# Transformer block: decayed linear attention, quantised expert layer, gated packed-weight FFN

A Trainium2 kernel in raw Bass, and a series of changes to it. Each change is traced through the code, then its result is given.

The kernel takes four batches of 512 tokens through three phases: attention over 16 chunks of 128 tokens, a dequantising phase that expands packed FFN weights, and a gated FFN over 11 inner tiles per batch. A quantised expert layer runs beside the other work, placed by `EXPERT0_STEPS` for batch 0 and by `EXPERT_STEPS` for later batches. Each engine has its own instruction stream, and hand-written semaphores order them. Attention uses PSUM banks 0 to 5 and the expert banks 6 and 7; for each bank a `full` and a `drained` count say which use it holds. The float32 projections and scores are built from a high part and a low part in three matmul passes.

## The inputs

The reference program's inputs, by name, type and shape:

~~~text
x: float32 [4, 512, 512]
fside_BxS2xS2_0: float32 [4, 512, 512]
ctx_1024: float32 [4, 512, 256]
L0_attn_Wq: float32 [512, 512]
L0_attn_Wk: float32 [512, 512]
L0_attn_Wv: float32 [512, 512]
L0_attn_Wo: float32 [512, 512]
L0_attn_rms_w: float32 [512]
L0_ffn_gate_up_packed: int32 [2816, 64]
L0_ffn_gate_up_scales: float16 [4, 2816]
L0_ffn_down_packed: int32 [512, 176]
L0_ffn_down_scales: float16 [11, 512]
~~~

## The kernel

This version passes the check below. Parts that the changes do not touch are left out, as marked.

~~~python
from contextlib import ExitStack
import numpy as np
import concourse.bass as bass
from concourse import mybir
ALU = mybir.AluOpType
ACT = mybir.ActivationFunctionType
AX = mybir.AxisListType
F32 = mybir.dt.float32
F32R = mybir.dt.float32r
F16 = mybir.dt.float16
BF16 = mybir.dt.bfloat16
U16 = mybir.dt.uint16
F8 = mybir.dt.float8e4
P = 128
B, T, E = 4, 512, 512
NC = T // P
NK = E // P
H, D = 16, 32
HG = P // D
NG = H // HG
ROT = D // 4
EPS = 1e-5
TABLE = {}
# ... lines 24 to 28 left out
TABLE_W = _at
# ... lines 30 to 39 left out
    def put(name, a):
        lo, hi = TABLE[name]
        table[:, lo:hi] = a.reshape(P, hi - lo)
# ... lines 43 to 56 left out
def token_moments(nc, dve, stats, mv, mom_done, i, var_done):
    even_mean, even_m2, odd_mean, odd_m2 = (stats[:, :, n] for n in (1, 2, 4, 5))
    nc.vector.tensor_tensor(mv[:, 2, :], even_mean, odd_mean, ALU.add).then_inc(mom_done, 1)
    nc.vector.tensor_tensor(mv[:, 3, :], even_mean, odd_mean, ALU.subtract).then_inc(mom_done, 1)
    nc.vector.tensor_tensor(mv[:, 4, :], even_m2, odd_m2, ALU.add).then_inc(mom_done, 1)
    dve.wait_ge(mom_done, i * 4 + 3)
    nc.vector.tensor_scalar(mv[:, 0, :], mv[:, 2, :], 0.5, None, ALU.mult)
# ... lines 64 to 67 left out
I = 1408
NI = I // P
GU_TILES = 2 * NI
WORD = 8
HALF = T // 2
KH = HALF // P
GU_HALVES, DN_HALVES = E // 4, I // 4
HALVES = GU_TILES * GU_HALVES + NK * DN_HALVES
VALUES_W = HALVES * 4 // 4
SCALES = (NK * GU_TILES, NI * NK)
SHARED_W = VALUES_W + sum(SCALES)
def scale_columns_of(shared):
    return shared[:, VALUES_W:SHARED_W]
QMAX = 127.0
Q_EPS = 1e-6
FFN_EPS = 1e-6
ROUND = 1.5 * 2.0 ** 23
EXPERT_USES = (["x_colmax", "w_colmax", "x_rows", "w_rows"] + [f"xq{k}" for k in range(NK)]
               + [f"wq{k}" for k in range(NK)] + ["w_scale"] + [f"gate_up{c}" for c in range(NC)]
               + ["a_colmax", "v_colmax", "a_rows", "v_rows"] + [f"aq{k}" for k in range(KH)]
               + [f"vq{k}" for k in range(KH)] + ["v_scale"] + [f"y{c}" for c in range(NC)] + ["x2T2", "x2T3"])
USES = len(EXPERT_USES) // 2
EXPERT_STEPS = {"w_maxima": 0, "w_maxima2": 1, "x_maxima": 3, "x_maxima2": 3, "columns": 4, "ratio": 4, "root": 4, "smooth": 5, "rows": 5, "scale_x": 6,
                "max_x": 7, "scale_w": 7, "max_w": 8, "round_x": 8, "clip_x": 8, "round_w": 9, "clip_w": 9, "xq01": 11,
                "xq23": 12, "wq01": 13, "wq23": 14, "w_scale": 15, "v_maxima": 16, "products01": 16, "rescale01": 16, "products23": 17, "rescale23": 17,
                "silu": 18, "gate": 18, "a_maxima": 19, "columns2": 19, "ratio2": 20, "root2": 20, "smooth2": 20,
                "rows2": 21, "scale_a": 21, "scale_v": 22, "max_a": 22, "max_v": 23, "round_a": 23, "clip_a": 23,
                "round_v": 24, "clip_v": 24, "aq": 25, "vq": 26, "v_scale": 26, "y01": 27, "rescale_y01": 27, "add01": 27, "y23": 28, "rescale_y23": 28, "add23": 28, "sum01": 28,
                "sum23": 29, "e_root": 29, "shift": 29, "normalise": 30}
OUTPUT_STEPS = {"rms": 0, "residual": 1, "moments": 14, "root": 15, "output": 17}
SPLIT = 7
assert max(OUTPUT_STEPS.values()) < 3 * SPLIT
LINKS = 14
QUAD = 4
def weight_pieces():
# ... lines 103 to 109 left out
PIECES = weight_pieces()
class Expert:
# ... lines 112 to 129 left out
    def bank(self, use):
        return self.ps[6 + EXPERT_USES.index(use) % 2]
    def wait_full(self, eng, b, use):
        n = EXPERT_USES.index(use)
        eng.wait_ge(self.full[n % 2], b * USES + n // 2 + 1)
    def wait_drained(self, eng, b, use):
        n = EXPERT_USES.index(use)
        eng.wait_ge(self.drained[n % 2], b * USES + n // 2 + 1)
    def start_use(self, pe, b, use):
        n = EXPERT_USES.index(use)
        if not isinstance(b, int) or b * USES + n // 2 > 0:
            pe.wait_ge(self.drained[n % 2], b * USES + n // 2)
        return self.full[n % 2]
    def drain_sem(self, use):
        return self.drained[EXPERT_USES.index(use) % 2]
# ... lines 145 to 230 left out
    def vector_steps(self, dve):
# ... lines 232 to 264 left out
        def scale_columns(b, use, src, width):
            self.wait_full(dve, b, use)
            for c in range(NC):
                step = nc.vector.tensor_tensor(act_s[:, c, 0:width] if use[0] in "xa" else src[:, c, 0:width],
                                               src[:, c, 0:width], self.bank(use)[:, 0:width], ALU.mult)
            step.then_inc(self.drain_sem(use), 1)
        def row_scale(b, use, src, width, slot):
# ... lines 272 to 281 left out
            nc.vector.reciprocal(small[:, slot + 2, :], small[:, slot + 1, :]).then_inc(self.inv_ready, 1)
        def w_maxima(b, columns):
            dve.wait_ge(self.w_in, (b + 1) * 16)
            column_max(w, columns, act_s[:, 1, :])
        def x_maxima(b, columns):
            if isinstance(b, int) and b == 0:
                dve.wait_ge(self.x1_done, NC)
            else:
                dve.wait_ge(self.x1_in, b * 16)
            column_max(xb, columns, act_s[:, 0, :])
        def v_maxima(b):
            dve.wait_ge(self.v_in, (b + 1) * 16)
            column_max(v, left, w[:, 0, HALF:E])
        def a_maxima(b):
            dve.wait_ge(self.gated, b + 1)
            column_max(act_s, left, act_s[:, 0, HALF:E])
        def rescale(b, prefix, chunks):
            self.wait_drained(dve, b, "w_scale" if prefix == "gate_up" else "v_scale")
            for c in chunks:
                use = f"{prefix}{c}"
                self.wait_full(dve, b, use)
                nc.vector.scalar_tensor_tensor(act_s[:, c, :], self.bank(use)[:, :], small[:, 7, c:c + 1],
                                               scale_row[:, :], ALU.mult, ALU.mult).then_inc(self.drain_sem(use), 1)
        def sums(b, chunks):
            for c in chunks:
                dve.wait_ge(self.summed, b * NC + c + 1)
                step = nc.vector.bn_stats(stats[:, c, :], xb[:, c, :])
            if c == NC - 1:
                then_wait(b, step)
                token_moments(nc, dve, stats, mv, self.mom, b, self.e_var)
        def shift(b):
            nonlocal linked
            dve.wait_ge(self.e_root, b + 1)
            then_wait(b, nc.vector.reciprocal(small[:, 13, :], small[:, 12, :]))
            nc.vector.scalar_tensor_tensor(small[:, 14, :], mv[:, 0, :], -1.0, small[:, 13, :], ALU.mult, ALU.mult)\
# ... lines 317 to 346 left out
    def tensor_steps(self, pe):
# ... lines 348 to 397 left out
        def products_second(b):
            self.wait_drained(pe, b, f"vq{KH - 2}")
            self.wait_drained(pe, b, f"vq{KH - 1}")
            integer_products(b, "y", KH, (0, 1))
        return {
# ... lines 403 to 419 left out
SHARE_HALVES = HALVES // B
WORD_LOADS = 3
CHUNKS = B * NC
SCORE_BANKS = (0, 1, 2, 5)
BANK_OF = {"qT": 0, "s0": 0, "v": 0, "kT": 1, "s1": 1, "attn": 1, "q": 2, "s2": 2, "k": 3, "kv": 3, "ss": 3, "y": 4,
           "s3": 5, "xT": 5}
def attention_order():
    yield from (("xT", 0), ("q", 0), ("k", 0), ("xT", 1), ("v", 0))
    for n in range(CHUNKS):
        yield from (("qT", n), ("kT", n), ("q", n + 1), ("k", n + 1), ("s0", n), ("s1", n), ("s2", n), ("s3", n))
        if n % NC < NC - 1:
            yield ("kv", n)
        yield from (("v", n + 1), ("attn", n), ("xT", n + 2), ("y", n), ("ss", n))
ATTENTION_USE = {}
_turns = [0] * 6
for _use in attention_order():
    if _use[1] < CHUNKS:
        ATTENTION_USE[_use] = (BANK_OF[_use[0]], _turns[BANK_OF[_use[0]]])
        _turns[BANK_OF[_use[0]]] += 1
EXPERT0_STEPS = {"w_maxima": (1, 2), "w_maxima2": (2, 2), "x_maxima": (4, 2), "x_maxima2": (5, 0), "columns": (5, 0), "ratio": (5, 1), "root": (5, 2),
                 "smooth": (5, 2), "rows": (5, 2), "scale_x": (6, 0), "max_x": (6, 2), "scale_w": (7, 0),
                 "round_x": (7, 0), "max_w": (7, 2), "clip_x": (8, 0), "xq01": (8, 0), "xq23": (8, 1),
                 "round_w": (8, 2), "clip_w": (9, 0), "wq01": (9, 0), "wq23": (9, 1), "w_scale": (9, 2),
                 "v_maxima": (10, 0), "products01": (10, 1), "rescale01": (10, 2), "products23": (11, 0),
                 "rescale23": (11, 1), "silu": (11, 2), "gate": (12, 0), "a_maxima": (12, 0), "columns2": (12, 0),
                 "ratio2": (12, 1), "root2": (12, 2), "smooth2": (12, 2), "rows2": (12, 2), "scale_a": (13, 0),
                 "max_a": (13, 0), "scale_v": (13, 1), "max_v": (13, 2), "round_a": (13, 2), "clip_a": (14, 0),
                 "round_v": (14, 0), "aq": (14, 0), "clip_v": (14, 1), "vq": (14, 2), "v_scale": (14, 2),
                 "y01": (15, 0), "rescale_y01": (15, 1), "y23": (15, 1), "add01": (15, 1), "rescale_y23": (15, 1),
                 "sum01": (15, 2), "add23": (15, 2), "sum23": (15, 2), "e_root": (15, 2), "shift": (15, 2),
                 "normalise": (15, 2)}
def attention_phase(nc, sem, a, memory, expert, x1):
    x, w_q, w_k, w_v, w_o, rms_w = (a[name] for name in ("x", "L0_attn_Wq", "L0_attn_Wk", "L0_attn_Wv", "L0_attn_Wo",
                                                         "L0_attn_rms_w"))
    table, masks = a["table"], a["masks"]
    shared, ident_ones, raw, xb, ps = (memory[name] for name in ("shared", "ident_ones", "raw", "xb", "ps"))
    with ExitStack() as ctx:
        def sb(name, shape, dt=F32):
            return ctx.enter_context(nc.sbuf_tensor(name, shape, dt))
# ... lines 459 to 490 left out
        def const(name):
            return tab[:, TABLE[name][0] - 2 * P:TABLE[name][1] - 2 * P]
        ident, ones = ident_ones[:, 0, :], ident_ones[:, 1, :]
        sq_halves = sq[:, :, :].rearrange("p g t -> p (g t)").bitcast(F16)
        scale_rows = sq_halves[:, 0:2 * P].rearrange("p (m n) -> p m n", m=2)
        ident16 = sq_halves[:, 2 * P:3 * P]
        tab_in, mask_in, wqkv_in, wo_in = (sem("tab_in"), sem("mask_in"), [sem(f"w{n}_in") for n in "qkv"],
                                           sem("wo_in"))
        x_loaded = [sem("x_even_loaded"), sem("x_odd_loaded")]
        z_first_loaded, z_loaded = sem("z_first_loaded"), sem("z_loaded")
        x1_first_stored, x1_stored = sem("x1_first_stored"), sem("x1_stored")
        words_in, bits_done, values_done = sem("words_in"), sem("bits_done"), sem("values_done")
        packed = sem("packed")
# ... lines 504 to 521 left out
        def sum_of(b):
            return xb if b == 0 else z
        def bank(u, n):
            return ps[ATTENTION_USE[u, n][0]]
        def in_groups(u, n):
            return bank(u, n)[:, :].rearrange("p (g t) -> p g t", g=NG)
        def wait_full(eng, u, n):
            m, at = ATTENTION_USE[u, n]
            eng.wait_ge(full[m], at + 1)
        def wait_drained(eng, u, n):
            m, at = ATTENTION_USE[u, n]
            eng.wait_ge(drained[m], at + 1)
        def drain_sem(u, n):
            return drained[ATTENTION_USE[u, n][0]]
        def state_ready(eng, n):
            b, c = divmod(n, NC)
            if c == 0:
                wait_drained(eng, "kv", n)
            else:
                eng.wait_ge(kv_done, b * (NC - 2) + c)
        def beside(steps, n, part):
            for name, place in EXPERT0_STEPS.items():
                if place == (n, part) and name in steps:
                    steps[name](0)
        gu_words = a["L0_ffn_gate_up_packed"].rearrange("(t p) w -> p t w", p=P).bitcast(U16)
        dn_words = a["L0_ffn_down_packed"].rearrange("(t p) w -> p t w", p=P).bitcast(U16)
        def packed_words(b):
            parts = []
            lo, hi = b * SHARE_HALVES, (b + 1) * SHARE_HALVES
            while lo < hi:
                in_gu = lo < GU_TILES * GU_HALVES
                base, row = (0, GU_HALVES) if in_gu else (GU_TILES * GU_HALVES, DN_HALVES)
                t, w = divmod(lo - base, row)
                whole = (min(hi, GU_TILES * GU_HALVES) - lo) // row if in_gu and w == 0 else 0
                tiles, width = (whole, row) if whole else (1, min(hi - lo, row - w))
                parts.append((gu_words if in_gu else dn_words, t, w, tiles, width))
                lo += tiles * width
            while len(parts) < WORD_LOADS:
                n = max(range(len(parts)), key=lambda m: parts[m][3])
                words, t, w, tiles, width = parts[n]
                parts[n:n + 1] = [(words, t, w, tiles // 2, width), (words, t + tiles // 2, w, tiles - tiles // 2, width)]
            assert len(parts) == WORD_LOADS
            loads, at = [], 0
            for words, t, w, tiles, width in parts:
                dst = halves[:, at:at + tiles * width].rearrange("p (t w) -> p t w", w=width)
                loads.append((dst, words[:, t:t + tiles, w:w + width]))
                at += tiles * width
            return loads
        block = ctx.enter_context(nc.Block())
        @block.sync
        def _(sp):
            def load_x(n):
                sp.dma_start(x_in[:, n % 2, :], x_v[n // NC][:, n % NC, :]).then_inc(x_loaded[n % 2], 16)
            def load_z(b, first):
                part = slice(0, 1) if first else slice(1, NC)
                sp.dma_start(sum_of(b)[:, part, :], x_v[b][:, part, :])\
                    .then_inc(z_first_loaded if first else z_loaded, 16)
            def store_x1(b, first):
                part, done = (slice(0, 1), 1) if first else (slice(1, NC), NC)
                sp.wait_ge(x1_done, b * NC + done)
                sp.dma_start(x1_v[b][:, part, :], z[:, part, :]).then_inc(x1_first_stored if first else x1_stored, 16)
            def load_words(b):
                for dst, src in packed_words(b):
                    sp.dma_start(dst, src).then_inc(words_in, 16)
            load_x(0)
            sp.dma_start(ident_ones[:, :, :], table[:, 0:2 * P].rearrange("p (m n) -> p m n", m=2))\
                .then_inc(ident_in, 16)
            sp.dma_start(raw[:, 1], w_k.rearrange("(k p) n -> p k n", p=P)).then_inc(wqkv_in[1], 16)
            gu_rows, dn_rows = scale_rows[0:SCALES[0], 0, :], scale_rows[0:SCALES[1], 1, :]
            sp.dma_start(gu_rows, a["L0_ffn_gate_up_scales"].rearrange("g (t p) -> (g t) p", p=P)).then_inc(scales_in, 16)
            sp.dma_start(dn_rows, a["L0_ffn_down_scales"].rearrange("g (t p) -> (g t) p", p=P)).then_inc(scales_in, 16)
            sp.dma_start(tab[:, :], table[:, 2 * P:TABLE_W]).then_inc(tab_in, 16)
            load_x(1)
            sp.dma_start(mask[:, :, :, :], masks.rearrange("p (j g c) -> p j g c", j=HG, g=NG)).then_inc(mask_in, 16)
            load_words(0)
            sp.wait_ge(w_ready, 4 * NK)
            load_z(0, True)
            load_z(0, False)
            load_z(1, True)
            load_z(1, False)
            sp.dma_start(expert.w[:, :, :], w_rows[0]).then_inc(expert.w_in, 16)
            for n in range(CHUNKS):
                b, c = divmod(n, NC)
                if n + 2 < CHUNKS:
                    wait_full(sp, "xT", n)
                    load_x(n + 2)
                if c == 0 and b >= 2:
# ... lines 609 to 617 left out
                if n == EXPERT0_STEPS["wq23"][0]:
                    expert.wait_full(sp, 0, f"wq{NK - 1}")
                    sp.dma_start(expert.v, v_rows[0]).then_inc(expert.v_in, 16)
            for first in (True, False):
                store_x1(B - 1, first)
            sp.wait_ge(x1_first_stored, (B - 1) * 16)
            sp.wait_ge(x1_stored, (B - 1) * 16)
        @block.scalar
        def _(act):
            steps = expert.scalar_steps(act)
            act.dma_start(raw[:, 0], w_q.rearrange("(k p) n -> p k n", p=P)).then_inc(wqkv_in[0], 16)
            act.dma_start(raw[:, 2], w_v.rearrange("(k p) n -> p k n", p=P)).then_inc(wqkv_in[2], 16)
            act.dma_start(raw[:, 3], w_o.rearrange("(k p) n -> p k n", p=P)).then_inc(wo_in, 16)
            act.dma_start(rms_col[:, :], rms_w.rearrange("(k p) -> p k", p=P), allow_slow_non_contiguous=True)\
                .then_inc(wo_in, 16)
            def weight_hi(n):
                for k in range(NK):
                    if n < 3:
                        act.wait_ge(wqkv_in[n], 16)
                    else:
                        act.wait_ge(wo_scaled, k + 1)
                    dst = wqkv_hi[:, n, k, :] if n < 3 else wo_hi[:, k, :]
                    nc.scalar.activation(dst, raw[:, n, k, :], ACT.Copy).then_inc(w_hi, 1)
            def x_hi(n):
                wait_full(act, "xT", n)
                nc.scalar.activation(xT_hi[:, n % 2], in_groups("xT", n), ACT.Copy).then_inc(xT_hi_done, 1)
            def projected(n, p):
                u = "qkv"[p]
                wait_full(act, u, n)
                nc.scalar.activation(qkv[:, n % 2, p * E:(p + 1) * E], bank(u, n)[:, :], ACT.Copy)\
                    .then_inc(drain_sem(u, n), 1)
# ... lines 649 to 659 left out
            def x1_of(b):
                act.wait_ge(ln_shift, b + 1)
                for c in range(NC):
                    nc.scalar.activation(sum_of(b)[:, c, :], sum_of(b)[:, c, :], ACT.Identity, bias=ln[:, 2, c:c + 1],
                                         scale=ln[:, 1, c:c + 1]).then_inc(x1_done, 1)
            def chunk(n):
                b, c = divmod(n, NC)
                wait_full(act, "kT", n)
                nc.scalar.activation(kT_hi[:, :, :], in_groups("kT", n), ACT.Copy).then_inc(kT_hi_done, 1)
                wait_full(act, "qT", n)
                nc.scalar.activation(qT_hi[:, :, :], in_groups("qT", n), ACT.Copy).then_inc(qT_hi_done, 1)
                if n + 1 < CHUNKS:
                    projected(n + 1, 0)
                    projected(n + 1, 1)
                if c == 0 and b > 0:
                    ln_root_of(b - 1)
                beside(steps, n, 0)
                if c == 0 and b > 0:
                    x1_of(b - 1)
                beside(steps, n, 1)
                wait_full(act, "attn", n)
                nc.scalar.activation(o_hi[:, :, :], in_groups("attn", n), ACT.Copy).then_inc(o_hi_done, 1)
                act.wait_ge(o_lo_done, n + 1)
                nc.scalar.activation(sq[:, :, :], in_groups("attn", n), ACT.Square).then_inc(drain_sem("attn", n), 1)
                if n + 1 < CHUNKS:
                    projected(n + 1, 2)
                if n + 2 < CHUNKS:
                    x_hi(n + 2)
                scale_values(n)
                beside(steps, n, 2)
                wait_full(act, "ss", n)
                nc.scalar.activation(rms[:, 0, c:c + 1], bank("ss", n)[:, 0:1], ACT.Sqrt, bias=eps,
                                     scale=1.0 / E).then_inc(drain_sem("ss", n), 1)
            x_hi(0)
            weight_hi(0)
            weight_hi(1)
            projected(0, 0)
            weight_hi(2)
            projected(0, 1)
            x_hi(1)
            projected(0, 2)
            weight_hi(3)
            act.wait_ge(ident_in, 16)
            nc.scalar.activation(ident16, ident, ACT.Copy).then_inc(ident16_set, 1)
            act.wait_ge(scale_ps, 2)
            nc.scalar.activation(scale_columns_of(shared), ps[6][:, 0:sum(SCALES)], ACT.Copy).then_inc(cols_set, 1)
            act.wait_ge(expert.biases_set, 4)
            for n in range(CHUNKS):
# ... lines 708 to 711 left out
        def _(pool):
            steps = expert.pool_steps(pool)
            def rotate(n):
# ... lines 715 to 723 left out
                pool.wait_ge(rot_a, 4 * (n + 1))
                nc.gpsimd.tensor_tensor(x1v, rot[:, 0], rot[:, 1], ALU.add).then_inc(rot_done, 1)
                nc.gpsimd.tensor_tensor(x2v, rot[:, 2], rot[:, 3], ALU.subtract).then_inc(rot_done, 1)
                pool.wait_ge(rot_done, 2 * (n + 1))
# ... lines 728 to 806 left out
            def chunk(n):
                b, c = divmod(n, NC)
                dve.wait_ge(kT_hi_done, n + 1)
                nc.vector.tensor_tensor(kT_lo[:, :, :], in_groups("kT", n), kT_hi[:, :, :].bitcast(F32),
                                        ALU.subtract).then_inc(drain_sem("kT", n), 1)
                dve.wait_ge(qT_hi_done, n + 1)
                step = nc.vector.tensor_tensor(qT_lo[:, :, :], in_groups("qT", n), qT_hi[:, :, :].bitcast(F32),
                                               ALU.subtract)
                if c > 0:
                    step = nc.vector.tensor_tensor(qdT[:, :, :], in_groups("qT", n),
                                                   const("q_decay").rearrange("p (g t) -> p g t", g=NG), ALU.mult)
                step.then_inc(drain_sem("qT", n), 1)
                if n > 0:
                    residual_of(n - 1)
                if c == 0 and b > 0:
                    moments_of(b - 1)
                beside(steps, n, 0)
                for j in range(HG):
                    wait_full(dve, f"s{j}", n)
                    nc.vector.tensor_tensor(masked[:, j], in_groups(f"s{j}", n), mask[:, j], ALU.mult)\
                        .then_inc(drain_sem(f"s{j}", n), 1)
                if c < NC - 1:
                    wait_full(dve, "kv", n)
                    state = kv[:, c % 2]
                    nc.vector.tensor_tensor(state, in_groups("kv", n),
                                            const("block_mask").unsqueeze(1).broadcast_to([P, NG, P]),
                                            ALU.mult).then_inc(drain_sem("kv", n), 1)
                if c == 0 and b > 0:
                    scale_and_shift_of(b - 1)
                beside(steps, n, 1)
                dve.wait_ge(o_hi_done, n + 1)
                nc.vector.tensor_tensor(o_lo[:, :, :], in_groups("attn", n), o_hi[:, :, :].bitcast(F32),
                                        ALU.subtract).then_inc(o_lo_done, 1)
                decode(n)
                if n + 2 < CHUNKS:
                    x_lo(n + 2)
                beside(steps, n, 2)
# ... lines 844 to 862 left out
        def _(pe):
            steps = expert.tensor_steps(pe)
            def passes(lh, ll, rh, rl):
                return (lh, rl), (lh, rh), (ll, rh)
            def start_use(u, n):
                m, at = ATTENTION_USE[u, n]
                if at > 0:
                    pe.wait_ge(drained[m], at)
                return full[m]
            def transpose_x(n):
                pe.wait_ge(x_loaded[n % 2], (n // 2 + 1) * 16)
                filled = start_use("xT", n)
                for k in range(NK):
                    last = nc.tensor.transpose(bank("xT", n)[:, k * P:(k + 1) * P], x_in[:, n % 2, k * P:(k + 1) * P],
                                               ident)
                last.then_inc(filled, 1)
            def project(n, p, ks=range(NK)):
                u = "qkv"[p]
                if ks[0] == 0:
                    start_use(u, n)
                    wait_drained(pe, "xT", n)
                for k in ks:
                    for m, (lhs, rhs) in enumerate(passes(xT_hi[:, n % 2, k, :], xT_lo[:, n % 2, k, :],
                                                          wqkv_hi[:, p, k, :], wqkv_lo[:, p, k, :])):
                        last = nc.tensor.matmul(bank(u, n)[:, :], lhs, rhs, start=(k == 0 and m == 0),
                                                stop=(k == NK - 1 and m == 2))
                if ks[-1] == NK - 1:
                    last.then_inc(full[BANK_OF[u]], 1)
            def chunk(n):
                c = n % NC
                pe.wait_ge(rot_done, 2 * (n + 1))
                for p, u in enumerate(("qT", "kT")):
                    filled = start_use(u, n)
                    for g in range(NG):
                        step = nc.tensor.transpose(bank(u, n)[:, g * P:(g + 1) * P],
                                                   qkv[:, n % 2, p * E + g * P:p * E + (g + 1) * P], ident)
                    step.then_inc(filled, 1)
                if n + 1 < CHUNKS:
                    project(n + 1, 0)
                    project(n + 1, 1)
                beside(steps, n, 0)
                wait_drained(pe, "qT", n)
                wait_drained(pe, "kT", n)
                filled = [start_use(f"s{j}", n) for j in range(HG)]
                for g in range(NG):
                    for m, (k_part, q_part) in enumerate(((kT_hi, qT_lo), (kT_hi, qT_hi), (kT_lo, qT_hi))):
                        for j in range(HG):
# ... lines 910 to 912 left out
                            if g == NG - 1 and m == 2:
                                step.then_inc(filled[j], 1)
                wait_drained(pe, "v", n)
                if c < NC - 1:
                    pe.wait_ge(kd_done, n // NC * (NC - 1) + c + 1)
                    filled = start_use("kv", n)
                    for g in range(NG):
                        step = nc.tensor.matmul(bank("kv", n)[:, g * P:(g + 1) * P], kd[:, n % 2, g * P:(g + 1) * P],
                                                qkv[:, n % 2, 2 * E + g * P:2 * E + (g + 1) * P], start=True, stop=True)
                    step.then_inc(filled, 1)
                if n + 1 < CHUNKS:
                    project(n + 1, 2, range(0, NK // 2))
# ... lines 925 to 934 left out
                for g in range(NG):
                    for j in range(HG):
                        h = g * HG + j
                        step = nc.tensor.matmul(out[j * D:(j + 1) * D, g * P:(g + 1) * P],
                                                qkv[:, n % 2, 2 * E + h * D:2 * E + (h + 1) * D],
                                                masked[:, j, g, :], start=(c == 0 and g == 0), stop=True,
                                                skip_group_check=True)
                step.then_inc(filled, 1)
                if n + 1 < CHUNKS:
                    project(n + 1, 2, range(NK // 2, NK))
                if n + 2 < CHUNKS:
                    transpose_x(n + 2)
                pe.wait_ge(o_lo_done, n + 1)
                filled = start_use("y", n)
                for k in range(NK):
                    for m, (lhs, rhs) in enumerate(passes(o_hi[:, k, :], o_lo[:, k, :], wo_hi[:, k, :], wo_lo[:, k, :])):
                        step = nc.tensor.matmul(bank("y", n)[:, :], lhs, rhs, start=(k == 0 and m == 0),
                                                stop=(k == NK - 1 and m == 2))
                step.then_inc(filled, 1)
                pe.wait_ge(sq_summed, n + 1)
                filled = start_use("ss", n)
                nc.tensor.matmul(bank("ss", n)[:, 0:1], sq[:, 0, :], ones[:, 0:1], start=True, stop=True)\
                    .then_inc(filled, 1)
                beside(steps, n, 2)
            pe.wait_ge(ident_in, 16)
            transpose_x(0)
            for p in range(3):
                pe.wait_ge(w_ready, (p + 1) * NK)
                project(0, p)
                if p == 1:
                    transpose_x(1)
            pe.wait_ge(ident16_set, 1)
            pe.wait_ge(scales_in, 32)
            at = 0
            for m, n in enumerate(SCALES):
                nc.tensor.matmul(ps[6][:, at:at + n], scale_rows[0:n, m, :], ident16[0:n, 0:n],
                                 start=True, stop=True).then_inc(scale_ps, 1)
                at += n
            pe.wait_ge(cols_set, 1)
            pe.wait_ge(w_ready, 4 * NK)
            for n in range(CHUNKS):
                chunk(n)
BUILDERS = ("pool", "act", "pool", "pool", "pool", "pool", "pool")
DIAGS = 8
DIAG_LEAD = 5
def weight_phase(nc, sem, memory, expert, weights, x1, a, x2_v, x2_stored):
# ... lines 981 to 986 left out
    with nc.sbuf_tensor("scale_diag", [P, DIAGS, QUAD, P], F16) as scale_diag, nc.Block() as block:
        def builder(m):
            return BUILDERS[m % len(BUILDERS)]
        def diag_free(eng, m):
            if m >= DIAGS:
                eng.wait_ge(w_ps, m - DIAGS + 1)
        def parts(m):
            name, k, col, n = PIECES[m][0:4]
# ... lines 995 to 997 left out
        def _(sp):
            sp.dma_start(x2_v[0], expert.xb[:, :, :]).then_inc(x2_stored, 16)
            sp.dma_start(expert.w[:, :, :], w_rows[1]).then_inc(expert.w_in, 16)
        @block.gpsimd
        def _(pool):
            for m, (_, _, _, n, _, _, col) in enumerate(PIECES):
                if builder(m) == "pool":
                    diag_free(pool, m)
                    nc.gpsimd.tensor_tensor(scale_diag[:, m % DIAGS, 0:n], ident.unsqueeze(1).broadcast_to([P, n, P]),
                                            scale_cols[:, col:col + n].unsqueeze(2).broadcast_to([P, n, P]),
                                            ALU.mult).then_inc(diag_by["pool"], 1)
# ... lines 1009 to 1026 left out
        def _(dve):
            for m in range(len(PIECES)):
                psum, hi, lo = parts(m)
                dve.wait_ge(w_hi_done, m + 1)
                nc.vector.tensor_tensor(lo, psum, hi.bitcast(F32), ALU.subtract).then_inc(w_lo_done, 1)
        @block.tensor
        def _(pe):
            for m, (_, _, _, n, start, stride, _) in enumerate(PIECES):
                pe.wait_ge(diag_by[builder(m)], sum(builder(i) == builder(m) for i in range(m + 1)))
                if m >= len(ps):
                    pe.wait_ge(w_lo_done, m - len(ps) + 1)
                for t in range(n):
                    last = nc.tensor.matmul(ps[m % len(ps)][:, t * P:(t + 1) * P],
                                            values[:, start + t * stride:start + t * stride + P],
                                            scale_diag[:, m % DIAGS, t, :], start=True, stop=True)
                last.then_inc(w_ps, 1)
def ffn_phase(nc, sem, memory, expert, weights, x1, a, x2_v, x2_stored, out):
    ident, ps, xb, w, v, biases = expert.ident, expert.ps, expert.xb, expert.w, expert.v, expert.biases
    wgu_hi, wgu_lo, wdn_hi, wdn_lo = weights
    with ExitStack() as ctx:
        def sb(name, shape, dt=F32):
            return ctx.enter_context(nc.sbuf_tensor(name, shape, dt))
# ... lines 1049 to 1067 left out
        def place(expert_steps, output_steps, b, wanted, output):
            def run(at):
                for places, steps, of, wants in ((OUTPUT_STEPS, output_steps, b - 1, output),
                                                 (EXPERT_STEPS, expert_steps, b + 1, wanted)):
                    for name, where in places.items():
                        if wants and where == at and name in steps:
                            steps[name](of)
            return run
# ... lines 1076 to 1102 left out
        def _(act):
            steps = expert.scalar_steps(act)
            def hidden_hi(b, it):
                act.wait_ge(h_done, b * NI + it + 1)
                if it >= 2:
                    act.wait_ge(down_read, b * (NI - 1) + it - 1)
                nc.scalar.activation(h_hi[:, it % 2, :], silu[:, it % 2, :], ACT.Copy).then_inc(h_hi_done, 1)
            def inner_tile(b, it, beside):
                act.wait_ge(gate_ps, b * NI + it + 1)
                if it >= 2:
                    act.wait_ge(h_lo_done, b * NI + it - 1)
                nc.scalar.activation(silu[:, it % 2, :], ps[4][:, :], ACT.Silu).then_inc(silu_done, 1)
                beside(3 * it)
                hidden_hi(b, it)
                beside(3 * it + 1)
                beside(3 * it + 2)
            def squares(b):
                for c in range(NC):
                    act.wait_ge(y_ps, b * NC + c + 1)
                    if c > 0:
                        act.wait_ge(y_sq, b * NC + c)
                    nc.scalar.activation(silu[:, 0, :], ps[c][:, :], ACT.Square, accum_out=f_small[:, 0, c:c + 1])\
                        .then_inc(y_sq, 1)
            def rms_root(b):
                act.wait_ge(y_sq, (b + 1) * NC)
                nc.scalar.activation(f_small[:, 1, :], f_small[:, 0, :], ACT.Sqrt, bias=ffn_eps, scale=1.0 / E)\
                    .then_inc(f_root, 1)
            def out_root(b):
                act.wait_ge(f_var, b + 1)
                nc.scalar.activation(f_small[:, 3, :], f_mv[:, 1, :], ACT.Sqrt, bias=ln_eps, scale=1.0 / E)\
                    .then_inc(f_ln_root, 1)
            def split_x2T(b):
                for k in range(NK):
                    act.wait_ge(x2T_ps, b * NK + k + 1)
                    nc.scalar.activation(x2T_hi[:, k, :], ps[4 + k][:, :], ACT.Copy).then_inc(x2T_hi_done, 1)
            output_steps = {"rms": rms_root, "root": out_root}
            def tiles(b, its, expert=True, output=False):
                for it in its:
                    inner_tile(b, it, place(steps, output_steps, b, expert, output))
            def to_next_batch(i, last):
                tiles(i, range(SPLIT, NI))
                squares(i)
                split_x2T(i + 1)
                tiles(i + 1, range(SPLIT), expert=not last, output=True)
            split_x2T(0)
            tiles(0, range(SPLIT))
            with act.Fori(0, B - 2) as i:
                to_next_batch(i, False)
            to_next_batch(B - 2, True)
            tiles(B - 1, range(SPLIT, NI), expert=False)
            squares(B - 1)
            rms_root(B - 1)
            out_root(B - 1)
        @block.gpsimd
        def _(pool):
            steps = expert.pool_steps(pool)
            def expert_of(b):
                for name in EXPERT_STEPS:
                    if name in steps:
                        steps[name](b)
            for b in range(1, B):
                expert_of(b)
        @block.vector
        def _(dve):
            dve.sem_inc(f_z, 1)
            steps = expert.vector_steps(dve)
            def hidden_lo(b, it):
                dve.wait_ge(h_hi_done, b * NI + it + 1)
                nc.vector.tensor_tensor(h_lo[:, it % 2, :], silu[:, it % 2, :], h_hi[:, it % 2, :].bitcast(F32),
                                        ALU.subtract).then_inc(h_lo_done, 1)
            def split_x2T(b):
                for k in range(NK):
                    dve.wait_ge(x2T_hi_done, b * NK + k + 1)
                    step = nc.vector.tensor_tensor(x2T_lo[:, k, :], ps[4 + k][:, :], x2T_hi[:, k, :].bitcast(F32),
                                                   ALU.subtract)
                    step.then_inc(x2T_lo_done, 1)
                    if k >= 2:
                        dve.sem_inc(expert.drain_sem(f"x2T{k}"), 1)
            def inner_tile(b, it, beside):
                beside(3 * it)
                dve.wait_ge(silu_done, b * NI + it + 1)
                dve.wait_ge(up_ps, b * NI + it + 1)
                nc.vector.tensor_tensor(silu[:, it % 2, :], ps[5][:, :], silu[:, it % 2, :], ALU.mult)\
                    .then_inc(h_done, 1)
                hidden_lo(b, it)
                beside(3 * it + 1)
                beside(3 * it + 2)
# ... lines 1190 to 1211 left out
            def tiles(b, its, expert=True, output=False):
                for it in its:
                    inner_tile(b, it, place(steps, output_steps, b, expert, output))
            def to_next_batch(i, last):
                tiles(i, range(SPLIT, NI))
                split_x2T(i + 1)
                tiles(i + 1, range(SPLIT), expert=not last, output=True)
# ... lines 1219 to 1228 left out
        def _(pe):
            steps = expert.tensor_steps(pe)
            def passes(*terms):
                return [p for lh, ll, rh, rl in terms for p in ((lh, rl), (lh, rh), (ll, rh))]
            def hidden(b, it, half, dst):
                cols = slice(half * I + it * P, half * I + (it + 1) * P)
                for k in range(NK):
# ... lines 1236 to 1242 left out
            def down(b, it):
                pe.wait_ge(h_lo_done, b * NI + it + 1)
                for c in range(NC):
# ... lines 1246 to 1249 left out
                                                stop=(it == NI - 1 and n == 2))
                    if it == NI - 1:
                        last.then_inc(y_ps, 1)
                if it < NI - 1:
                    last.then_inc(down_read, 1)
            def transpose_x2(b):
                pe.wait_ge(x2_done, (b + 1) * NC)
                for k in range(NK):
                    if k >= 2:
                        filled = expert.start_use(pe, b, f"x2T{k}")
                    for c in range(NC):
                        last = nc.tensor.transpose(ps[4 + k][:, c * P:(c + 1) * P], xb[:, c, k * P:(k + 1) * P],
                                                   ident)
                    last.then_inc(x2T_ps, 1)
                    if k >= 2:
                        pe.sem_inc(filled, 1)
            def inner_tile(b, it, beside):
                if it > 0:
                    pe.wait_ge(silu_done, b * NI + it)
                hidden(b, it, 0, ps[4]).then_inc(gate_ps, 1)
                beside(3 * it)
                if it > 0:
                    pe.wait_ge(h_done, b * NI + it)
                hidden(b, it, 1, ps[5]).then_inc(up_ps, 1)
                beside(3 * it + 1)
                if it == 1:
                    pe.wait_ge(f_z, b * NC + 1)
                if it > 0:
                    down(b, it - 1)
                beside(3 * it + 2)
            def tiles(b, its, expert=True):
                for it in its:
                    inner_tile(b, it, place(steps, {}, b, expert, False))
            def to_next_batch(i, last):
                tiles(i, range(SPLIT, NI))
                down(i, NI - 1)
                transpose_x2(i + 1)
                tiles(i + 1, range(SPLIT), expert=not last)
# ... lines 1288 to 1294 left out
def build(nc, a, x1, x2, out):
    with ExitStack() as ctx:
        def sem(name):
            return ctx.enter_context(nc.semaphore(name))
        def sb(name, shape, dt=F32):
            return ctx.enter_context(nc.sbuf_tensor(name, shape, dt))
        memory = {}
        for_weights = ctx.enter_context(ExitStack())
        memory["shared"] = for_weights.enter_context(nc.sbuf_tensor("shared", [P, SHARED_W], F32, side="right"))[:, :]
# ... lines 1304 to 1312 left out
        memory["ps"] = [ctx.enter_context(nc.psum_tensor(f"ps{n}", [P, 512], F32)) for n in range(8)]
# ... lines 1314 to 1321 left out
_INS = ['x', 'fside_BxS2xS2_0', 'ctx_1024', 'L0_attn_Wq', 'L0_attn_Wk', 'L0_attn_Wv', 'L0_attn_Wo', 'L0_attn_rms_w',
        'L0_ffn_gate_up_packed', 'L0_ffn_gate_up_scales', 'L0_ffn_down_packed', 'L0_ffn_down_scales']
def kernel(**inputs):
# ... lines 1325 to 1333 left out
    for name, a in given.items():
        arrays[f"in_{name}_dram"] = a
        args[name] = nc.dram_tensor(f"in_{name}_dram", a.shape, _mybir.dt.from_np(a.dtype), kind="ExternalInput").ap()
    x1 = nc.dram_tensor("x1_dram", (B, T, E), _mybir.dt.float32, kind="Internal").ap()
    x2 = nc.dram_tensor("x2_dram", (B, T, E), _mybir.dt.float32, kind="Internal").ap()
    out = nc.dram_tensor("out_0_dram", (B, T, E), _mybir.dt.float32, kind="ExternalOutput").ap()
# ... lines 1340 to 1343 left out
~~~

## The check

Each version is built for the chip and then run in the instruction-level simulator with its race detector on. The run must end, and the outputs must be finite and agree with the reference within bounds. A version can fail by a data race (a PSUM bank conflict among them), a semaphore race, a deadlock, NaN or inf, wrong values, a read of memory that it has not written, or a refusal by the build. The simulator fills memory that was never written with NaN and refuses most reads of bytes that still belong to an earlier tile.

## Change 1, to the kernel above

~~~diff
--- before.py
+++ after.py
@@ -888,8 +888,20 @@
                                                 stop=(k == NK - 1 and m == 2))
                 if ks[-1] == NK - 1:
                     last.then_inc(full[BANK_OF[u]], 1)
+            def scale_columns():
+                pe.wait_ge(ident16_set, 1)
+                pe.wait_ge(scales_in, 32)
+                at = 0
+                for m, n in enumerate(SCALES):
+                    nc.tensor.matmul(ps[6][:, at:at + n], scale_rows[0:n, m, :], ident16[0:n, 0:n],
+                                     start=True, stop=True).then_inc(scale_ps, 1)
+                    at += n
             def chunk(n):
                 c = n % NC
+                if n == 0:
+                    project(1, 0)
+                    scale_columns()
+                    project(1, 1)
                 pe.wait_ge(rot_done, 2 * (n + 1))
                 for p, u in enumerate(("qT", "kT")):
                     filled = start_use(u, n)
@@ -897,7 +909,7 @@
                         step = nc.tensor.transpose(bank(u, n)[:, g * P:(g + 1) * P],
                                                    qkv[:, n % 2, p * E + g * P:p * E + (g + 1) * P], ident)
                     step.then_inc(filled, 1)
-                if n + 1 < CHUNKS:
+                if 0 < n < CHUNKS - 1:
                     project(n + 1, 0)
                     project(n + 1, 1)
                 beside(steps, n, 0)
~~~

The tensor engine's `chunk(0)` now runs `project(1, 0)`, a new `scale_columns()` and `project(1, 1)` before its transposes, while the scale matmuls ahead of the chunk loop stay. Two things are to be checked: whether every write to `ps[6]` and read of `scale_rows` and `ident16` is ordered against the scalar engine's accesses, and whether the moved projections keep the bank turns in `ATTENTION_USE`.

The prologue's loop over `SCALES` raises `scale_ps` to 2. The scalar engine reads `ps[6]` after `act.wait_ge(scale_ps, 2)` and then raises `cols_set`. The tensor engine passes `pe.wait_ge(cols_set, 1)` before `chunk(0)`, so the second pair of matmuls overwrites `ps[6]` only after that read; `scale_ps` ends at 4, which the one wait accepts. `scale_rows` and `ident16` are views of `sq`, next written by `ACT.Square` after `wait_full(act, "attn", n)`. The matmuls that raise that count stand later in `chunk(0)`, and the Trainium skill's TensorE page has matmuls complete in program order, so the reads are over.

`q` 1 has turn 1 in bank 2 and `k` 1 turn 1 in bank 3, while the transposes `qT` and `kT` use banks 0 and 1. Each bank's sequence is unchanged. `start_use` asks for one drain per bank, from `projected(0, 0)` and `projected(0, 1)` in the scalar prologue. The tensor engine first awaits the second drain of bank 2 at `s2`, after the transposes. `0 < n < CHUNKS - 1` skips chunks 0 and 15, so every projection runs once.

Verdict: it passes the check.

Result: the version passed the check.

## Change 2, on top of change 1

~~~diff
--- before.py
+++ after.py
@@ -424,9 +424,12 @@
 BANK_OF = {"qT": 0, "s0": 0, "v": 0, "kT": 1, "s1": 1, "attn": 1, "q": 2, "s2": 2, "k": 3, "kv": 3, "ss": 3, "y": 4,
            "s3": 5, "xT": 5}
 def attention_order():
-    yield from (("xT", 0), ("q", 0), ("k", 0), ("xT", 1), ("v", 0))
+    yield from (("xT", 0), ("q", 0), ("k", 0), ("xT", 1), ("v", 0), ("q", 1), ("k", 1))
     for n in range(CHUNKS):
-        yield from (("qT", n), ("kT", n), ("q", n + 1), ("k", n + 1), ("s0", n), ("s1", n), ("s2", n), ("s3", n))
+        yield from (("qT", n), ("kT", n))
+        if n > 0:
+            yield from (("q", n + 1), ("k", n + 1))
+        yield from (("s0", n), ("s1", n), ("s2", n), ("s3", n))
         if n % NC < NC - 1:
             yield ("kv", n)
         yield from (("v", n + 1), ("attn", n), ("xT", n + 2), ("y", n), ("ss", n))
@@ -494,7 +497,7 @@
         sq_halves = sq[:, :, :].rearrange("p g t -> p (g t)").bitcast(F16)
         scale_rows = sq_halves[:, 0:2 * P].rearrange("p (m n) -> p m n", m=2)
         ident16 = sq_halves[:, 2 * P:3 * P]
-        tab_in, mask_in, wqkv_in, wo_in = (sem("tab_in"), sem("mask_in"), [sem(f"w{n}_in") for n in "qkv"],
+        tab_in, mask_in, wqkv_in, wo_in = (sem("tab_in"), sem("mask_in"), [[sem(f"w{n}_in_{m}") for m in range(2)] for n in "qkv"],
                                            sem("wo_in"))
         x_loaded = [sem("x_even_loaded"), sem("x_odd_loaded")]
         z_first_loaded, z_loaded = sem("z_first_loaded"), sem("z_loaded")
@@ -543,6 +546,9 @@
             for name, place in EXPERT0_STEPS.items():
                 if place == (n, part) and name in steps:
                     steps[name](0)
+        def load_half(eng, n, weight, half):
+            ks = slice(half * KH, (half + 1) * KH)
+            eng.dma_start(raw[:, n, ks], weight.rearrange("(k p) n -> p k n", p=P)[:, ks]).then_inc(wqkv_in[n][half], 16)
         gu_words = a["L0_ffn_gate_up_packed"].rearrange("(t p) w -> p t w", p=P).bitcast(U16)
         dn_words = a["L0_ffn_down_packed"].rearrange("(t p) w -> p t w", p=P).bitcast(U16)
         def packed_words(b):
@@ -584,15 +590,14 @@
                 for dst, src in packed_words(b):
                     sp.dma_start(dst, src).then_inc(words_in, 16)
             load_x(0)
-            sp.dma_start(ident_ones[:, :, :], table[:, 0:2 * P].rearrange("p (m n) -> p m n", m=2))\
-                .then_inc(ident_in, 16)
-            sp.dma_start(raw[:, 1], w_k.rearrange("(k p) n -> p k n", p=P)).then_inc(wqkv_in[1], 16)
+            load_half(sp, 0, w_q, 0)
+            load_half(sp, 1, w_k, 0)
+            sp.dma_start(tab[:, :], table[:, 2 * P:TABLE_W]).then_inc(tab_in, 16)
+            load_half(sp, 2, w_v, 0)
+            sp.dma_start(mask[:, :, :, :], masks.rearrange("p (j g c) -> p j g c", j=HG, g=NG)).then_inc(mask_in, 16)
             gu_rows, dn_rows = scale_rows[0:SCALES[0], 0, :], scale_rows[0:SCALES[1], 1, :]
             sp.dma_start(gu_rows, a["L0_ffn_gate_up_scales"].rearrange("g (t p) -> (g t) p", p=P)).then_inc(scales_in, 16)
             sp.dma_start(dn_rows, a["L0_ffn_down_scales"].rearrange("g (t p) -> (g t) p", p=P)).then_inc(scales_in, 16)
-            sp.dma_start(tab[:, :], table[:, 2 * P:TABLE_W]).then_inc(tab_in, 16)
-            load_x(1)
-            sp.dma_start(mask[:, :, :, :], masks.rearrange("p (j g c) -> p j g c", j=HG, g=NG)).then_inc(mask_in, 16)
             load_words(0)
             sp.wait_ge(w_ready, 4 * NK)
             load_z(0, True)
@@ -625,15 +630,19 @@
         @block.scalar
         def _(act):
             steps = expert.scalar_steps(act)
-            act.dma_start(raw[:, 0], w_q.rearrange("(k p) n -> p k n", p=P)).then_inc(wqkv_in[0], 16)
-            act.dma_start(raw[:, 2], w_v.rearrange("(k p) n -> p k n", p=P)).then_inc(wqkv_in[2], 16)
+            act.dma_start(ident_ones[:, :, :], table[:, 0:2 * P].rearrange("p (m n) -> p m n", m=2))\
+                .then_inc(ident_in, 16)
+            load_half(act, 0, w_q, 1)
+            load_half(act, 1, w_k, 1)
+            act.dma_start(x_in[:, 1, :], x_v[0][:, 1, :]).then_inc(x_loaded[1], 16)
+            load_half(act, 2, w_v, 1)
             act.dma_start(raw[:, 3], w_o.rearrange("(k p) n -> p k n", p=P)).then_inc(wo_in, 16)
             act.dma_start(rms_col[:, :], rms_w.rearrange("(k p) -> p k", p=P), allow_slow_non_contiguous=True)\
                 .then_inc(wo_in, 16)
             def weight_hi(n):
                 for k in range(NK):
                     if n < 3:
-                        act.wait_ge(wqkv_in[n], 16)
+                        act.wait_ge(wqkv_in[n][k // KH], 16)
                     else:
                         act.wait_ge(wo_scaled, k + 1)
                     dst = wqkv_hi[:, n, k, :] if n < 3 else wo_hi[:, k, :]
@@ -664,11 +673,14 @@
                                          scale=ln[:, 1, c:c + 1]).then_inc(x1_done, 1)
             def chunk(n):
                 b, c = divmod(n, NC)
+                if n == 0:
+                    projected(1, 0)
+                    projected(1, 1)
                 wait_full(act, "kT", n)
                 nc.scalar.activation(kT_hi[:, :, :], in_groups("kT", n), ACT.Copy).then_inc(kT_hi_done, 1)
                 wait_full(act, "qT", n)
                 nc.scalar.activation(qT_hi[:, :, :], in_groups("qT", n), ACT.Copy).then_inc(qT_hi_done, 1)
-                if n + 1 < CHUNKS:
+                if 0 < n < CHUNKS - 1:
                     projected(n + 1, 0)
                     projected(n + 1, 1)
                 if c == 0 and b > 0:
@@ -693,8 +705,8 @@
             x_hi(0)
             weight_hi(0)
             weight_hi(1)
+            weight_hi(2)
             projected(0, 0)
-            weight_hi(2)
             projected(0, 1)
             x_hi(1)
             projected(0, 2)
@@ -956,6 +968,9 @@
                     project(n + 1, 2, range(NK // 2, NK))
                 if n + 2 < CHUNKS:
                     transpose_x(n + 2)
+                if n == 0:
+                    pe.wait_ge(cols_set, 1)
+                    pe.wait_ge(w_ready, 4 * NK)
                 pe.wait_ge(o_lo_done, n + 1)
                 filled = start_use("y", n)
                 for k in range(NK):
@@ -975,15 +990,6 @@
                 project(0, p)
                 if p == 1:
                     transpose_x(1)
-            pe.wait_ge(ident16_set, 1)
-            pe.wait_ge(scales_in, 32)
-            at = 0
-            for m, n in enumerate(SCALES):
-                nc.tensor.matmul(ps[6][:, at:at + n], scale_rows[0:n, m, :], ident16[0:n, 0:n],
-                                 start=True, stop=True).then_inc(scale_ps, 1)
-                at += n
-            pe.wait_ge(cols_set, 1)
-            pe.wait_ge(w_ready, 4 * NK)
             for n in range(CHUNKS):
                 chunk(n)
 BUILDERS = ("pool", "act", "pool", "pool", "pool", "pool", "pool")
~~~

The change splits the q, k and v weight loads into halves over two queues, reorders the opening loads and projections, and leaves the scale matmuls to `scale_columns` inside `chunk(0)`. Two things are to be checked: whether the waits on `ident16_set`, `scale_ps` and `cols_set` can all be met in the new engine orders, and whether each `raw` half is read only after its own `wqkv_in` semaphore.

On the scalar engine `ident16_set` follows `projected(0, 2)` and `weight_hi(3)`. Its bank waits up to there are for `xT` 0 and 1 and for `q`, `k` and `v` 0, all filled in the tensor prologue. `project(1, 0)`, ahead of `scale_columns()`, needs one drain of bank 2, from `projected(0, 0)`, and two of bank 5. `scale_columns` raises `scale_ps` to 2; the scalar engine copies `ps[6]`, raises `cols_set` and enters `chunk(0)`, where `projected(1, 0)` and `projected(1, 1)` wait for fills issued ahead of the transposes. `pe.wait_ge(cols_set, 1)` stands later, before the `y` matmuls, and ahead of the expert's `columns` at `(5, 0)`. No circle closes.

`KH` is 2 and `NK` is 4, so half 0 holds k = 0, 1 and half 1 holds k = 2, 3. Six loads raise six separate semaphores by 16 each. `weight_hi` waits on `wqkv_in[n][k // KH]`, index 0, 0, 1, 1, before reading `raw[:, n, k, :]`, and the Trainium skill's DMA page takes the full 16 as all data landed. `w_hi` still rises in the order of weights 0 to 3.

Verdict: it passes the check.

Result: the version passed the check.

## Change 3, on top of change 2

~~~diff
--- before.py
+++ after.py
@@ -82,18 +82,19 @@
 Q_EPS = 1e-6
 FFN_EPS = 1e-6
 ROUND = 1.5 * 2.0 ** 23
-EXPERT_USES = (["x_colmax", "w_colmax", "x_rows", "w_rows"] + [f"xq{k}" for k in range(NK)]
-               + [f"wq{k}" for k in range(NK)] + ["w_scale"] + [f"gate_up{c}" for c in range(NC)]
-               + ["a_colmax", "v_colmax", "a_rows", "v_rows"] + [f"aq{k}" for k in range(KH)]
-               + [f"vq{k}" for k in range(KH)] + ["v_scale"] + [f"y{c}" for c in range(NC)] + ["x2T2", "x2T3"])
+EXPERT_USES = (["x_colmax", "w_colmax", "x_rows", "w_rows", "w_scale"] + [f"xq{k}" for k in range(NK)]
+               + [f"wq{k}" for k in range(NK)] + [f"gate_up{c}" for c in range(NC)]
+               + ["a_colmax", "v_colmax", "a_rows", "v_rows", "v_scale"] + [f"aq{k}" for k in range(KH)]
+               + [f"vq{k}" for k in range(KH)] + [f"y{c}" for c in range(NC)] + ["x2T2", "x2T3"])
 USES = len(EXPERT_USES) // 2
-EXPERT_STEPS = {"w_maxima": 0, "w_maxima2": 1, "x_maxima": 3, "x_maxima2": 3, "columns": 4, "ratio": 4, "root": 4, "smooth": 5, "rows": 5, "scale_x": 6,
-                "max_x": 7, "scale_w": 7, "max_w": 8, "round_x": 8, "clip_x": 8, "round_w": 9, "clip_w": 9, "xq01": 11,
-                "xq23": 12, "wq01": 13, "wq23": 14, "w_scale": 15, "v_maxima": 16, "products01": 16, "rescale01": 16, "products23": 17, "rescale23": 17,
-                "silu": 18, "gate": 18, "a_maxima": 19, "columns2": 19, "ratio2": 20, "root2": 20, "smooth2": 20,
-                "rows2": 21, "scale_a": 21, "scale_v": 22, "max_a": 22, "max_v": 23, "round_a": 23, "clip_a": 23,
-                "round_v": 24, "clip_v": 24, "aq": 25, "vq": 26, "v_scale": 26, "y01": 27, "rescale_y01": 27, "add01": 27, "y23": 28, "rescale_y23": 28, "add23": 28, "sum01": 28,
-                "sum23": 29, "e_root": 29, "shift": 29, "normalise": 30}
+EXPERT_STEPS = {"w_maxima": 0, "w_maxima2": 1, "x_maxima": 3, "x_maxima2": 4, "columns": 6, "ratio": 6, "root": 6,
+                "smooth": 6, "rows": 7, "scale_x": 7, "max_x": 8, "scale_w": 8, "max_w": 9, "round_x": 9, "clip_x": 9,
+                "round_w": 10, "clip_w": 10, "w_scale": 11, "xq01": 13, "xq23": 14, "wq01": 15, "wq23": 16,
+                "products01": 17, "rescale01": 17, "v_maxima": 18, "products23": 18, "rescale23": 18, "silu": 18,
+                "gate": 19, "a_maxima": 20, "columns2": 22, "ratio2": 22, "root2": 22, "smooth2": 22, "rows2": 23,
+                "scale_a": 23, "max_a": 23, "scale_v": 24, "max_v": 24, "round_a": 24, "clip_a": 24, "round_v": 25,
+                "clip_v": 25, "v_scale": 25, "aq": 26, "vq": 27, "y01": 28, "rescale_y01": 28, "y23": 29,
+                "rescale_y23": 29, "sum01": 29, "sum23": 29, "e_root": 30, "shift": 30, "normalise": 30}
 OUTPUT_STEPS = {"rms": 0, "residual": 1, "moments": 14, "root": 15, "output": 17}
 SPLIT = 7
 assert max(OUTPUT_STEPS.values()) < 3 * SPLIT
@@ -304,6 +305,10 @@
                                                scale_row[:, :], ALU.mult, ALU.mult).then_inc(self.drain_sem(use), 1)
         def sums(b, chunks):
             for c in chunks:
+                if not isinstance(b, int) or b > 0:
+                    self.wait_drained(dve, b, f"y{c}")
+                    nc.vector.tensor_tensor(xb[:, c, :], xb[:, c, :], act_s[:, c, :], ALU.add).then_inc(self.summed, 1)
+            for c in chunks:
                 dve.wait_ge(self.summed, b * NC + c + 1)
                 step = nc.vector.bn_stats(stats[:, c, :], xb[:, c, :])
             if c == NC - 1:
@@ -441,13 +446,13 @@
         _turns[BANK_OF[_use[0]]] += 1
 EXPERT0_STEPS = {"w_maxima": (1, 2), "w_maxima2": (2, 2), "x_maxima": (4, 2), "x_maxima2": (5, 0), "columns": (5, 0), "ratio": (5, 1), "root": (5, 2),
                  "smooth": (5, 2), "rows": (5, 2), "scale_x": (6, 0), "max_x": (6, 2), "scale_w": (7, 0),
-                 "round_x": (7, 0), "max_w": (7, 2), "clip_x": (8, 0), "xq01": (8, 0), "xq23": (8, 1),
-                 "round_w": (8, 2), "clip_w": (9, 0), "wq01": (9, 0), "wq23": (9, 1), "w_scale": (9, 2),
+                 "round_x": (7, 0), "max_w": (7, 2), "w_scale": (8, 0), "clip_x": (8, 0), "xq01": (8, 0), "xq23": (8, 1),
+                 "round_w": (8, 2), "clip_w": (9, 0), "wq01": (9, 0), "wq23": (9, 1),
                  "v_maxima": (10, 0), "products01": (10, 1), "rescale01": (10, 2), "products23": (11, 0),
                  "rescale23": (11, 1), "silu": (11, 2), "gate": (12, 0), "a_maxima": (12, 0), "columns2": (12, 0),
                  "ratio2": (12, 1), "root2": (12, 2), "smooth2": (12, 2), "rows2": (12, 2), "scale_a": (13, 0),
-                 "max_a": (13, 0), "scale_v": (13, 1), "max_v": (13, 2), "round_a": (13, 2), "clip_a": (14, 0),
-                 "round_v": (14, 0), "aq": (14, 0), "clip_v": (14, 1), "vq": (14, 2), "v_scale": (14, 2),
+                 "max_a": (13, 0), "scale_v": (13, 1), "max_v": (13, 2), "round_a": (13, 2), "v_scale": (14, 0),
+                 "clip_a": (14, 0), "round_v": (14, 0), "aq": (14, 0), "clip_v": (14, 1), "vq": (14, 2),
                  "y01": (15, 0), "rescale_y01": (15, 1), "y23": (15, 1), "add01": (15, 1), "rescale_y23": (15, 1),
                  "sum01": (15, 2), "add23": (15, 2), "sum23": (15, 2), "e_root": (15, 2), "shift": (15, 2),
                  "normalise": (15, 2)}
@@ -1159,8 +1164,8 @@
                     inner_tile(b, it, place(steps, output_steps, b, expert, output))
             def to_next_batch(i, last):
                 tiles(i, range(SPLIT, NI))
+                split_x2T(i + 1)
                 squares(i)
-                split_x2T(i + 1)
                 tiles(i + 1, range(SPLIT), expert=not last, output=True)
             split_x2T(0)
             tiles(0, range(SPLIT))
@@ -1271,16 +1276,16 @@
                 if it < NI - 1:
                     last.then_inc(down_read, 1)
             def transpose_x2(b):
-                pe.wait_ge(x2_done, (b + 1) * NC)
-                for k in range(NK):
-                    if k >= 2:
-                        filled = expert.start_use(pe, b, f"x2T{k}")
-                    for c in range(NC):
+                filled = {k: expert.start_use(pe, b, f"x2T{k}") for k in range(2, NK)}
+                for c in range(NC):
+                    pe.wait_ge(x2_done, b * NC + c + 1)
+                    for k in range(NK):
                         last = nc.tensor.transpose(ps[4 + k][:, c * P:(c + 1) * P], xb[:, c, k * P:(k + 1) * P],
                                                    ident)
-                    last.then_inc(x2T_ps, 1)
-                    if k >= 2:
-                        pe.sem_inc(filled, 1)
+                        if c == NC - 1:
+                            last.then_inc(x2T_ps, 1)
+                for bank in filled.values():
+                    pe.sem_inc(bank, 1)
             def inner_tile(b, it, beside):
                 if it > 0:
                     pe.wait_ge(silu_done, b * NI + it)
~~~

The change reorders `EXPERT_USES` and the step tables, moves later batches' additions into `sums`, runs `split_x2T` before `squares`, and transposes x2 chunk by chunk. Two things are to be checked: whether the last `Square` into `silu[:, 0, :]` is ordered before the next tile's `Silu` write there, and whether `summed` gets exactly `NC` increments per batch, each after its `act_s` chunk is ready.

Each of the four `Square` activations writes `silu[:, 0, :]`, and number `c`, for `c > 0`, waits for `y_sq` at `b * NC + c`. The fourth therefore confirms the three before it, not itself. `to_next_batch` now goes from `squares(i)` straight to tile 0, whose `Silu` writes `silu[:, it % 2, :]`, slot 0, after waiting on `gate_ps` alone. The `x2T_hi_done` increments now come from activations issued ahead of the Squares, so they vouch for none of them. The wait for the fourth count is in `rms_root`, at place 0, and `beside(3 * it)` runs after the `Silu`. The Trainium skill's ScalarE page lets back-to-back ACTIVATEs overlap by about 93 ns, so issue order does not show the last `Square` finished.

`add01` and `add23` are gone from `EXPERT_STEPS`, so for batches 1 to 3 `sums` raises `summed` once per chunk, four in all. Each addition waits for the drain that `rescale` attaches to its `act_s[:, c, :]` write. Batch 0 skips the new branch. `summed` holds, but the last `Square` and the next `Silu` race on `silu`.

Verdict: it fails with a data race.

Result: the version failed with a data race.

~~~text
RaceCondition: Single-core race (core 0)
WRITE(silu) without proper synchronization with prior op WRITE(silu) which is Activation instruction #368, but this WRITE is only synchronized with Activation instructions through #367.
Prior Instruction I-5164 : ACT Activation wait:S[y_sq]>=R[Activation_tmp_5155] out=[dt.float32@silu_set:[[1024, 128], [1, 512]], dt.float32@f_small_set+3:[[16, 128], [1, 1]]] in=[dt.float32@ps3_set:[[512, 128], [1, 512]], 0, 1, 0] func=ActivationFunctionType.Square  update:S[y_sq]++1
Current Instruction I-5170 : ACT Activation wait:S[gate_ps]>=R[Activation_tmp_5167] out=[dt.float32@silu_set:[[1024, 128], [1, 512]]] in=[dt.float32@ps4_set:[[512, 128], [1, 512]], 0, 1, 0] func=ActivationFunctionType.Silu  update:S[silu_done]++1
~~~
